# Attention stage: the weighted subtraction of the second softmax is divided between VectorE, GpSimd and the transposes, and PSUM reads are divided again between VectorE and ScalarE

A Trainium2 kernel in raw Bass, reviewed for correctness before it was run.

## The reference

~~~python
import numpy as np
import jax
import jax.numpy as jnp
def _softmax(x, axis=-1):
    return jax.nn.softmax(x, axis=axis)
def _gelu(x):
    return jax.nn.gelu(x, approximate=True)
def _silu(x):
    return jax.nn.silu(x)
def _sigmoid(x):
    return jax.nn.sigmoid(x)
def _layernorm(x, axis=-1, eps=1e-05):
    m = jnp.mean(x, axis=axis, keepdims=True)
    v = jnp.var(x, axis=axis, keepdims=True)
    return (x - m) / jnp.sqrt(v + eps)
def _scatter_add(tgt, idx, src, axis=0):
    return tgt.at[idx].add(src)
def _segment_sum(src, seg, n):
    return jax.ops.segment_sum(src, seg, n)
kernel_name = 'mk_prb_d1_jaxref_r4_59cea6'
def setup_inputs(seed: int=0):
    np.random.seed(seed)
    _w = jnp.asarray
    def _L0_attn_setup():
        import jax, jax.numpy as jnp
        import numpy as np
        D_MODEL = 512
        NUM_HEADS = 16
        HEAD_DIM = D_MODEL // NUM_HEADS
        LAYER_IDX = 0
        NUM_LAYERS = 13
        REINIT_LAMBDA = 0.8
        def _heads(t, B, S):
            return t.reshape(B, S, NUM_HEADS, HEAD_DIM).transpose(0, 2, 1, 3)
        key = jax.random.key(seed)
        ks = jax.random.split(key, 8)
        B, S = (2, 512)
        x = jax.random.normal(ks[0], (B, S, D_MODEL), dtype=jnp.float32)
        init = 1.0 / np.sqrt(D_MODEL)
        def w(k):
            return jax.random.uniform(k, (D_MODEL, D_MODEL), dtype=jnp.float32, minval=-init, maxval=init)
        lam_init = REINIT_LAMBDA * ((LAYER_IDX + 1) / NUM_LAYERS)
        return {'x': x, 'q1_w': w(ks[1]), 'k1_w': w(ks[2]), 'q2_w': w(ks[3]), 'k2_w': w(ks[4]), 'v_w': w(ks[5]), 'o_w': w(ks[6]), 'lambda_param': jnp.full((NUM_HEADS,), lam_init, dtype=jnp.float32)}
    _L0_attn_in = _L0_attn_setup()
    def _L0_ffn_setup():
        import jax, jax.numpy as jnp
        import numpy as np
        B, S, H = (1, 256, 512)
        E, K = (32, 4)
        F, FS = (352, 1408)
        CAP = 64
        def silu(x):
            return x * jax.nn.sigmoid(x)
        key = jax.random.key(seed)
        ks = jax.random.split(key, 9)
        sc = 0.02
        return {'hidden_states': jax.random.normal(ks[0], (B, S, H), jnp.float32), 'Wr': jax.random.normal(ks[1], (H, E), jnp.float32) * sc, 'Wg': jax.random.normal(ks[2], (E, H, F), jnp.float32) * sc, 'Wu': jax.random.normal(ks[3], (E, H, F), jnp.float32) * sc, 'Wd': jax.random.normal(ks[4], (E, F, H), jnp.float32) * sc, 'Wsg': jax.random.normal(ks[5], (H, FS), jnp.float32) * sc, 'Wsu': jax.random.normal(ks[6], (H, FS), jnp.float32) * sc, 'Wsd': jax.random.normal(ks[7], (FS, H), jnp.float32) * sc, 'Wse': jax.random.normal(ks[8], (H, 1), jnp.float32) * sc}
    _L0_ffn_in = _L0_ffn_setup()
    _d = {'L0_attn_x': _L0_attn_in['x'], 'L0_attn_q1_w': _L0_attn_in['q1_w'], 'L0_attn_k1_w': _L0_attn_in['k1_w'], 'L0_attn_q2_w': _L0_attn_in['q2_w'], 'L0_attn_k2_w': _L0_attn_in['k2_w'], 'L0_attn_v_w': _L0_attn_in['v_w'], 'L0_attn_o_w': _L0_attn_in['o_w'], 'L0_attn_lambda_param': _L0_attn_in['lambda_param'], 'L0_ffn_Wr': _L0_ffn_in['Wr'], 'L0_ffn_Wg': _L0_ffn_in['Wg'], 'L0_ffn_Wu': _L0_ffn_in['Wu'], 'L0_ffn_Wd': _L0_ffn_in['Wd'], 'L0_ffn_Wsg': _L0_ffn_in['Wsg'], 'L0_ffn_Wsu': _L0_ffn_in['Wsu'], 'L0_ffn_Wsd': _L0_ffn_in['Wsd'], 'L0_ffn_Wse': _L0_ffn_in['Wse']}
    _x0 = _d['L0_attn_x']
    _d['L0_attn_x'] = jax.random.normal(jax.random.fold_in(jax.random.key(seed), 1), (2, 2048, 512), dtype=_x0.dtype)
    del _x0
    return _d
def reference(L0_attn_x, L0_attn_q1_w, L0_attn_k1_w, L0_attn_q2_w, L0_attn_k2_w, L0_attn_v_w, L0_attn_o_w, L0_attn_lambda_param, L0_ffn_Wr, L0_ffn_Wg, L0_ffn_Wu, L0_ffn_Wd, L0_ffn_Wsg, L0_ffn_Wsu, L0_ffn_Wsd, L0_ffn_Wse):
    def _L0_attn_ref(x, q1_w, k1_w, q2_w, k2_w, v_w, o_w, lambda_param):
        import jax, jax.numpy as jnp
        import numpy as np
        D_MODEL = 512
        NUM_HEADS = 16
        HEAD_DIM = D_MODEL // NUM_HEADS
        LAYER_IDX = 0
        NUM_LAYERS = 13
        REINIT_LAMBDA = 0.8
        def _heads(t, B, S):
            return t.reshape(B, S, NUM_HEADS, HEAD_DIM).transpose(0, 2, 1, 3)
        B, S, _ = x.shape
        q1 = _heads(x @ q1_w.T, B, S)
        k1 = _heads(x @ k1_w.T, B, S)
        q2 = _heads(x @ q2_w.T, B, S)
        k2 = _heads(x @ k2_w.T, B, S)
        v = _heads(x @ v_w.T, B, S)
        scale = jnp.sqrt(jnp.float32(HEAD_DIM))
        attn1 = jax.nn.softmax(jnp.einsum('bhqd,bhkd->bhqk', q1, k1) / scale, axis=-1)
        attn2 = jax.nn.softmax(jnp.einsum('bhqd,bhkd->bhqk', q2, k2) / scale, axis=-1)
        lam = lambda_param.reshape(1, NUM_HEADS, 1, 1)
        out = jnp.einsum('bhqk,bhkd->bhqd', attn1 - lam * attn2, v)
        out = out.transpose(0, 2, 1, 3).reshape(B, S, D_MODEL)
        return out @ o_w.T
    def _L0_ffn_ref(hidden_states, Wr, Wg, Wu, Wd, Wsg, Wsu, Wsd, Wse):
        import jax, jax.numpy as jnp
        import numpy as np
        B, S, H = (1, 256, 512)
        E, K = (32, 4)
        F, FS = (352, 1408)
        CAP = 64
        def silu(x):
            return x * jax.nn.sigmoid(x)
        b, s_len, h = hidden_states.shape
        x = hidden_states.reshape(-1, h)
        T = x.shape[0]
        probs = jax.nn.softmax(x @ Wr, axis=-1)
        topw, topi = jax.lax.top_k(probs, K)
        topw = topw / jnp.sum(topw, axis=-1, keepdims=True)
        shared = silu(x @ Wsg) * (x @ Wsu) @ Wsd
        shared = shared * jax.nn.sigmoid(x @ Wse)
        sel = topi.reshape(-1)
        w = topw.reshape(-1)
        tok = jnp.repeat(jnp.arange(T), K)
        oh = jax.nn.one_hot(sel, E, dtype=jnp.int32)
        pos = (jnp.cumsum(oh, axis=0) * oh).sum(-1) - 1
        valid = (pos < CAP).astype(x.dtype)
        posc = jnp.clip(pos, 0, CAP - 1)
        xe = jnp.zeros((E, CAP, h), x.dtype).at[sel, posc].add(x[tok] * valid[:, None])
        g = silu(jnp.einsum('ech,ehf->ecf', xe, Wg))
        u = jnp.einsum('ech,ehf->ecf', xe, Wu)
        ye = jnp.einsum('ecf,efh->ech', g * u, Wd)
        y_pair = ye[sel, posc] * (w * valid)[:, None]
        out = shared.at[tok].add(y_pair)
        return out.reshape(b, s_len, h)
    x = L0_attn_x
    xn = _layernorm(x, axis=-1)
    x = x + _L0_attn_ref(xn, L0_attn_q1_w, L0_attn_k1_w, L0_attn_q2_w, L0_attn_k2_w, L0_attn_v_w, L0_attn_o_w, L0_attn_lambda_param) + _L0_ffn_ref(xn, L0_ffn_Wr, L0_ffn_Wg, L0_ffn_Wu, L0_ffn_Wd, L0_ffn_Wsg, L0_ffn_Wsu, L0_ffn_Wsd, L0_ffn_Wse)
    return x
_drawn_inputs = setup_inputs
def setup_inputs(seed=0):
    import zlib
    import numpy as np
    out = dict(_drawn_inputs(seed))
    spreads = {'L0_attn_lambda_param': (0.0615384615957737, 0.6)}
    factors = {'L0_attn_q1_w': 8.0,
     'L0_attn_k1_w': 8.0,
     'L0_attn_q2_w': 8.0,
     'L0_attn_k2_w': 8.0,
     'L0_attn_v_w': 6.492,
     'L0_attn_o_w': 6.309,
     'L0_ffn_Wr': 8.0,
     'L0_ffn_Wg': 7.86,
     'L0_ffn_Wu': 7.695,
     'L0_ffn_Wd': 7.691,
     'L0_ffn_Wse': 53.712,
     'L0_ffn_Wsg': 8.0,
     'L0_ffn_Wsu': 8.0,
     'L0_ffn_Wsd': 8.0}
    for name, (base, spread) in spreads.items():
        noise = np.random.default_rng([zlib.crc32(name.encode()), seed]).standard_normal(out[name].shape)
        drawn = base * np.exp(spread * noise) if base else spread * noise
        out[name] = jnp.asarray(drawn.astype(out[name].dtype))
    for name, factor in factors.items():
        out[name] = (out[name] * factor).astype(out[name].dtype)
    return out
~~~

## The kernel before

This version passed the check below.

Parts that the change does not touch are left out, as marked.

~~~python
from contextlib import ExitStack
import concourse.bass as bass
from concourse import mybir
ALU = mybir.AluOpType
ACT = mybir.ActivationFunctionType
F32 = mybir.dt.float32
F32R = mybir.dt.float32r
BF16 = mybir.dt.bfloat16
I32 = mybir.dt.int32
U32 = mybir.dt.uint32
AX_X = mybir.AxisListType.X
P = 128
B, S, D = 2, 2048, 512
H, DH = 16, 32
T = B * S
KT = D // P
BLK = 512
NBLK = T // BLK
BPB = S // BLK
TPB = BLK // P
HEADS = B * H
ITERS = HEADS * BPB
E, TOPK, CAP = 32, 4, 64
F, FS = 352, 1408
FT = 88
FN = F // FT
FSN = FS // P
ROW = D + 16
C_TOK, C_W, C_E = D, D + 1, D + 1 + TOPK
LN_EPS = 1e-5
FAR = 1.0e6
Q_SCALE = float(DH) ** -0.5
NG = 4 * KT
NGV = NG + TPB
def allocators(nc, ctx, stage):
    def sb(name, shape, dt=F32):
        return ctx.enter_context(nc.sbuf_tensor(f"{stage}_{name}", shape, dt))
    def ps(name, shape, dt=F32):
        return ctx.enter_context(nc.psum_tensor(f"{stage}_{name}", shape, dt))
    def sem(name):
        return ctx.enter_context(nc.semaphore(f"{stage}_{name}"))
# ... lines 42 to 51 left out
def project(nc, x, w_dram, wr_dram, xe, xnt_d, qd, kd, vd, gate_d):
    with ExitStack() as ctx:
        sb, ps, sem = allocators(nc, ctx, "project")
        passed = sem("passed")
        NW = 5
# ... lines 57 to 112 left out
        def _(sp):
# ... lines 114 to 116 left out
            with sp.Fori(0, B) as b:
                with sp.Fori(0, BPB) as c:
                    blk = b * BPB + c
                    for n in range(NG):
                        m, ft = n // KT, n % KT
                        for part, stage, ready in ((0, hi, hi_ready), (1, lo, lo_ready)):
                            sp.wait_ge(ready, blk * NG + n + 1)
                            src = stage[:, n % 2, :].bitcast(F32)
                            if m % 2 == 0:
                                dst = qd[bass.ds(b, 1), 4 * ft:4 * ft + 4, bass.ds(c, 1), part * DH:(part + 1) * DH, m // 2, :]
                                dst = dst.rearrange("b h c d t -> (b c h) d t")
                            else:
                                dst = kd[bass.ds(b, 1), 4 * ft:4 * ft + 4, part * DH:(part + 1) * DH, m // 2, bass.ds(c * BLK, BLK)]
                                dst = dst.rearrange("b h d t -> (b h) d t")
                            sp.dma_start(dst, src).then_inc(out_slot[n % 2], 16)
# ... lines 132 to 142 left out
        def _(pool):
            pool.memset(ident[:, :], 0.0).then_inc(iotas, 1)
            pool.memset(before[:, :], 1.0).then_inc(iotas, 1)
            pool.memset(ones[:, :], 1.0).then_inc(consts, 1)
# ... lines 147 to 154 left out
            pool.wait_ge(iotas, 7)
            pool.affine_select(out=ident[:, :], in_=ident[:, :], compare_op=ALU.not_equal, fill=1.0, base=0,
                               pattern=[[-1, P]], channel_multiplier=1).then_inc(consts, 1)
            pool.affine_select(out=before[:, :], in_=before[:, :], compare_op=ALU.is_ge, fill=0.0, base=-1,
# ... lines 159 to 162 left out
            pool.wait_ge(iotas, 8)
            pool.tensor_scalar(e_slot[:, :], e_iota[:, :], float(CAP), None, ALU.mult).then_inc(consts, 1)
            pool.wait_ge(blank_ready, 1)
            for j in range(E * CAP // P):
                pool.dma_start(xe[j * P:(j + 1) * P, :], blank[:, :]).then_inc(blank_out, 16)
            pool.wait_ge(blank_out, E * CAP // P * 16)
            with pool.Fori(0, NBLK) as i:
# ... lines 170 to 173 left out
                for t in range(TPB):
                    for k in range(TOPK):
                        pool.indirect_dma_start(xe, bass.IndirectOffsetOnAxis(idx[:, t, k:k + 1], 0), xn[:, t, :], None,
                                                bounds_check=E * CAP - 1, oob_is_err=False).then_inc(sent, 16)
            pool.wait_ge(sent, NBLK * TPB * TOPK * 16)
        @block.tensor
        def _(pe):
            pe.wait_ge(consts, 5)
            pe.wait_ge(weights_in, (NW + 1) * 16)
            with pe.Fori(0, NBLK) as i:
                pe.wait_ge(xn_ready, i + 1)
                for t in range(TPB):
                    if t >= 2:
                        pe.wait_ge(xnT_ready, i * TPB + t - 1)
                    for k in range(KT):
                        last = pe.transpose(p_turn[t % 2][:, k, :], xn[:, t, k * P:(k + 1) * P], ident[:, :])
                    last.then_inc(turned, 1)
                pe.wait_ge(xnT_ready, i * TPB + TPB)
# ... lines 192 to 196 left out
                for n in range(NGV):
                    if n >= 4:
                        pe.wait_ge(lo_ready, i * NG + n - 3)
                    for k in range(KT):
                        if n < NG:
                            lhs, rhs = w[:, n // KT, k, (n % KT) * P:(n % KT + 1) * P], xnT[:, k, :]
                        else:
                            lhs, rhs = xnT[:, k, (n - NG) * P:(n - NG + 1) * P], w[:, 4, k, :]
                        last = pe.matmul(p_proj[n % 4][:, :], lhs, rhs, start=(k == 0), stop=(k == KT - 1))
                    last.then_inc(proj_done, 1)
                    if n == 5:
                        pe.wait_ge(mask_ready, i + 1)
                        for t in range(TPB):
                            pe.matmul(p_pos[:, t, 0:E], before[:, :], mask[:, t, :], start=True, stop=False)
                            for t2 in range(t):
                                pe.matmul(p_pos[:, t, 0:E], ones[:, :], mask[:, t2, :], start=False, stop=False)
                            last = pe.matmul(p_pos[:, t, 0:E], ones[:, :], carry_b[:, :], start=False, stop=True)
                        last.then_inc(pos_ready, 1)
        @block.scalar
        def _(act):
# ... lines 217 to 224 left out
            def a_block(i, more):
# ... lines 226 to 237 left out
                for n in range(NGV):
                    act.wait_ge(proj_done, i * NGV + n + 1)
                    if n < NG:
                        act.wait_ge(out_slot[n % 2], (i * (NG // 2) + n // 2) * 32 + 32)
                        act.activation(hi[:, n % 2, :], p_proj[n % 4][:, :], ACT.Copy,
                                       scale=Q_SCALE if (n // KT) % 2 == 0 else 1.0).then_inc(hi_ready, 1)
                    else:
                        v = n - NG
                        act.wait_ge(v_slot[v % 2], (i * (TPB // 2) + v // 2) * 16 + 16)
                        act.activation(vout[:, v % 2, :], p_proj[n % 4][:, :], ACT.Copy).then_inc(v_ready, 1)
                    if more and n == 9:
                        std_of(i + 1)
            act.wait_ge(eps_ready, 2)
            std_of(0)
            with act.Fori(0, NBLK - 1) as i:
                a_block(i, True)
            a_block(NBLK - 1, False)
            act.wait_ge(xnT_out, NBLK * 16 + 16)
        @block.vector
        def _(dve):
# ... lines 258 to 264 left out
            def norm(i):
# ... lines 266 to 274 left out
                dve.wait_ge(var_ready, i + 1)
                if not isinstance(i, int) or i:
                    dve.wait_ge(sent, i * (TPB * TOPK * 16))
                for t in range(TPB):
                    last = dve.tensor_scalar(xn[:, t, 0:D], xin[:, t, :], mv[:, t, 0:1], rstd[:, t:t + 1], ALU.subtract, ALU.mult)
                last.then_inc(xn_ready, 1)
                dve.tensor_copy(xn[:, :, C_TOK], tok_f[:, :]).then_inc(x_free, 1)
            def route(i):
# ... lines 283 to 291 left out
                rlink(last, i)
                dve.tensor_scalar(ntop[:, :], top[:, :, 0], -1.0, None, ALU.mult).then_inc(top_ready, 1)
                rlink(dve.tensor_copy(xn[:, :, C_E:C_E + TOPK], topi[:, :, 0:TOPK]), i)
                rlink(dve.tensor_tensor(eq[:, :, :, :],
                                        e_iota[:, :].rearrange("p (a b e) -> p a b e", a=1, b=1).broadcast_to([P, TPB, TOPK, E]),
                                        xn[:, :, C_E:C_E + TOPK].rearrange("p t (k a) -> p t k a", a=1).broadcast_to([P, TPB, TOPK, E]),
                                        ALU.is_equal), i)
                with nc.allow_low_precision(reason="0 or 1"):
                    rlink(dve.tensor_reduce(mask[:, :, :], eq[:, :, :, :].rearrange("p t k e -> p t e k"), AX_X, ALU.add), i)
                dve.tensor_reduce(blk_n[:, :], mask[:, :, :].rearrange("p t e -> p e t"), AX_X, ALU.add).then_inc(mask_ready, 1)
                dve.wait_ge(ex_ready, i * (TPB + 1) + TPB + 1)
                rlink(dve.reciprocal(exr[:, :], exs[:, :]), i)
                rlink(dve.tensor_tensor(xn[:, :, C_W:C_W + TOPK], ex[:, :, :],
                                        exr[:, :].rearrange("p (t a) -> p t a", a=1).broadcast_to([P, TPB, TOPK]), ALU.mult), i)
                rlink(dve.tensor_scalar(se_e[:, :], se_e[:, :], 1.0, None, ALU.add), i)
                dve.reciprocal(gate[:, bass.ds(i * TPB, TPB)], se_e[:, :]).then_inc(gate_ready, 1)
            def place(i):
                dve.wait_ge(pos_ready, i + 1)
                rlink(dve.tensor_scalar(over[:, :, :], p_pos[:, :, 0:E], CAP - 0.5, FAR, ALU.is_gt, ALU.mult), i)
                rlink(dve.tensor_tensor(slot[:, :, :], p_pos[:, :, 0:E],
                                        e_slot[:, :].rearrange("p (a e) -> p a e", a=1).broadcast_to([P, TPB, E]), ALU.add), i)
                dve.wait_ge(mask_ready, i + 1)
                rlink(dve.tensor_tensor(carry[:, :], carry[:, :], blk_n[:, :], ALU.add), i)
                rlink(dve.tensor_tensor(slot[:, :, :], slot[:, :, :], over[:, :, :], ALU.add), i)
                rlink(dve.tensor_tensor(picked[:, :, :, :], eq[:, :, :, :],
                                        slot[:, :, :].rearrange("p t (a e) -> p t a e", a=1).broadcast_to([P, TPB, TOPK, E]),
                                        ALU.mult), i)
                rlink(dve.tensor_reduce(idx_f[:, :, :], picked[:, :, :, :], AX_X, ALU.add), i)
                rlink(dve.tensor_copy(carry_b[:, :], carry[:, :]), i)
                dve.tensor_copy(idx[:, :, :], idx_f[:, :, :]).then_inc(idx_ready, 1)
                rlink(dve.tensor_scalar(tok_f[:, :], tok_f[:, :], float(BLK), None, ALU.add), i)
            def split(i, ns):
                for n in ns:
                    dve.wait_ge(hi_ready, i * NG + n + 1)
                    dve.scalar_tensor_tensor(lo[:, n % 2, :], p_proj[n % 4][:, :], Q_SCALE if (n // KT) % 2 == 0 else 1.0,
                                             hi[:, n % 2, :].bitcast(F32), ALU.mult, ALU.subtract).then_inc(lo_ready, 1)
            def v_block(i, more):
                route(i)
                split(i, range(0, 6))
                place(i)
                split(i, range(6, 9))
                if more:
                    norm(i + 1)
                split(i, range(9, NG))
            norm(0)
            with dve.Fori(0, NBLK - 1) as i:
                v_block(i, True)
            v_block(NBLK - 1, False)
            dve.wait_ge(idx_ready, NBLK)
HALF = S // 2
TILES = ITERS * TPB
PAIRS = TILES // 2
HUGE = 3.0e38
TURN, MEET, LEAVE = 3, 5, 6
def tile_of(i, t, back):
    d, place = divmod(t - back, TPB)
    if isinstance(i, int) and not 0 <= i + d < ITERS:
        return None
    return i + d, place
def attend(nc, qd, kd, vd, lam, od):
    with ExitStack() as ctx:
        sb, ps, sem = allocators(nc, ctx, "attend")
        passed = sem("passed")
        q = [sb(f"q{t}", [P, 2, P], F32R) for t in range(TPB)]
        k = sb("k", [P, 2, 2, S], F32R)
        v = sb("v", [P, S // P, DH])
        p = [[sb(f"p{m + 1}_{t}", [P, S]) for m in range(2)] for t in range(TPB)]
        aT = [sb(f"aT{t}", [P, S // P, 2 * P]) for t in range(2)]
        ident = sb("ident", [P, P])
        fold = sb("fold", [P, DH])
        lamb = sb("lamb", [P, H])
        low = sb("low", [P, TPB, 2])
        nmax = sb("nmax", [P, TPB, 2])
        sums = sb("sums", [P, TPB, 2])
        recip = sb("recip", [P, TPB, 2])
        coef1 = sb("coef1", [P, 1])
        coef = sb("coef", [P, 1])
        keep = sb("keep", [P, 2])
        o_sb = sb("o_sb", [P, 2 * P])
        o_out = [sb(f"o_out{j}", [P, 2, DH]) for j in range(2)]
        p_s = [ps(f"p_s{j}", [P, HALF]) for j in range(2)]
        p_t = [ps(f"p_t{j}", [P, TPB, P]) for j in range(2)]
        p_o = ps("p_o", [P, 2 * P])
        p_f = ps("p_f", [P, 2, DH])
        lam_in, consts, iotas, k_in, v_in = map(sem, ("lam_in", "consts", "iotas", "k_in", "v_in"))
        q_in = [sem(f"q_in{t}") for t in range(TPB)]
        scores, lifted, expd, recipd, coefs, scaled = map(sem, ("scores", "lifted", "expd", "recipd", "coefs", "scaled"))
        turned, read_dve, read_act, av_done, o_read, folded, o_ready, kept = map(
            sem, ("turned", "read_dve", "read_act", "av_done", "o_read", "folded", "o_ready", "kept"))
        o_slot = [sem(f"o_slot{j}") for j in range(2)]
        block = ctx.enter_context(nc.Block())
        def run(eng, step):
            for i in range(2):
                for t in range(TPB):
                    step(i, t)
            with eng.Fori(2, ITERS) as i:
                for t in range(TPB):
                    step(i, t)
            for n in range(LEAVE - 1):
                step(ITERS + n // TPB, n % TPB)
        @block.sync
        def _(sp):
            def loads(i, new_head=None, v_head=None):
                for t in range(TPB):
                    if not isinstance(i, int) or i:
                        sp.wait_ge(scores, i * 16 - 16 + 4 * t + 4)
                    if t == 0 and new_head is not None:
                        for part in range(2):
                            for dup in range(2):
                                r = part * 64 + dup * DH
                                sp.dma_start(k[r:r + DH, bass.ds(new_head % 2, 1), :, :].bitcast(F32).rearrange("p o m t -> p (o m) t"),
                                             kd[bass.ds(new_head, 1), part * DH:(part + 1) * DH, :, :].rearrange("o p m t -> (o p) m t"))\
                                  .then_inc(k_in, 16)
                    for dup in range(2):
                        sp.dma_start(q[t][dup * 64:dup * 64 + 64, :, :].bitcast(F32),
                                     qd[bass.ds(i, 1), :, :, t * P:(t + 1) * P].rearrange("o p m t -> (o p) m t")).then_inc(q_in[t], 16)
                    if t == 3 and v_head is not None:
                        if not isinstance(v_head, int) or v_head:
                            sp.wait_ge(av_done, v_head * (S // P // 2))
                        sp.dma_start(v[:, :, :], vd[bass.ds(v_head, 1), :, :, :].rearrange("o p t d -> (o p) t d")).then_inc(v_in, 16)
# ... lines 412 to 415 left out
            def results(i, j):
                sp.wait_ge(o_ready, i * 2 + j + 1)
                sp.dma_start(od[bass.ds(i, 1), :, 2 * j:2 * j + 2, :].rearrange("o p t d -> (o p) t d"), o_out[j][:, :, :])\
                  .then_inc(o_slot[j], 16)
            sp.dma_start(lamb[:, :], lam.broadcast_to([P, H])).then_inc(lam_in, 16)
            loads(0, new_head=0, v_head=0)
            for i in range(1, BPB):
                loads(i)
            with sp.Fori(1, HEADS) as g:
                loads(g * BPB, new_head=g)
                loads(g * BPB + 1, v_head=g)
                with sp.Fori(2, BPB) as c:
                    loads(g * BPB + c)
            for n in range(PAIRS - 5, PAIRS):
                results(n // 2, n % 2)
            for j in range(2):
                sp.wait_ge(o_slot[j], ITERS * 16 + 16)
        @block.tensor
        def _(pe):
            def half(i, t, n):
                if n == 0:
                    pe.wait_ge(q_in[t], i * 32 + 32)
                    if t == 0:
                        pe.wait_ge(k_in, (i // BPB) * 64 + 64)
                if not isinstance(i, int) or i or t or n >= 2:
                    pe.wait_ge(lifted, i * 16 + 4 * t + n - 1)
                for c in range(2):
                    at = (n % 2) * HALF + c * 512
                    last = pe.matmul(p_s[n % 2][:, c * 512:(c + 1) * 512], q[t][:, n // 2, :],
                                     k[:, bass.ds((i // BPB) % 2, 1), n // 2, at:at + 512].rearrange("p o t -> p (o t)"),
                                     start=True, stop=True)
                last.then_inc(scores, 1)
            def turn(i, t, n):
                tile = i * 4 + t
                if n % 2 == 0:
                    pe.wait_ge(scaled, tile * 2 + n // 2 + 1)
                if n == 2:
                    pe.wait_ge(read_dve, tile + 1)
                elif n == 3 or not isinstance(i, int) or i or t:
                    pe.wait_ge(read_act, tile * 3 + {0: -1, 1: 0, 3: 1}[n])
                for c in range(4):
                    at = (4 * n + c) * P
                    pe.matmul(p_t[n % 2][:, c, :], p[t][0][:, at:at + P], ident[:, :], start=True, stop=False, is_transpose=True)
                    last = pe.matmul(p_t[n % 2][:, c, :], p[t][1][:, at:at + P], ident[:, :], start=False, stop=True, is_transpose=True)
                last.then_inc(turned, 1)
            def meet(i, j, n):
                if n == 0:
                    pe.wait_ge(o_read, i * 2 + j + 1)
                    pe.wait_ge(v_in, (i // BPB) * 16 + 16)
                    pe.wait_ge(read_act, (i * 4 + 2 * j) * 3 + 6)
                    pe.wait_ge(read_dve, (i * 4 + 2 * j) + 2)
                for c in range(4):
                    last = pe.matmul(p_o[c * DH:(c + 1) * DH, :], v[:, 4 * n + c, :], aT[j][:, 4 * n + c, :],
                                     start=(n == 0), stop=(n == 3), tile_position=(0, c * DH))
                if n == 3:
                    last.then_inc(av_done, 1)
            def fold_o(i, j):
                pe.wait_ge(o_read, i * 2 + j + 2)
                pe.wait_ge(o_ready, i * 2 + j) if not isinstance(i, int) or i or j else None
                for c in range(2):
                    last = pe.matmul(p_f[:, c, :], o_sb[:, c * P:(c + 1) * P], fold[:, :], start=True, stop=True)
                last.then_inc(folded, 1)
            def step(i, t):
                here, old, met, left = (tile_of(i, t, b) for b in (0, TURN, MEET, LEAVE))
                for n in range(4):
                    if here:
                        half(i, t, n)
                    if t % 2 and met:
                        meet(met[0], met[1] // 2, n)
                    if t % 2 == 0 and left and n == 2:
                        fold_o(left[0], left[1] // 2)
                    if old:
                        turn(*old, n)
            pe.wait_ge(consts, 2)
            run(pe, step)
        @block.scalar
        def _(act):
            def read(i, t, n):
                act.wait_ge(turned, (i * 4 + t) * 4 + n + 1)
                act.activation(aT[t // 2][:, 4 * n:4 * n + 4, (t % 2) * P:(t % 2 + 1) * P], p_t[n % 2][:, :, :], ACT.Copy)\
                   .then_inc(read_act, 1)
            def exp(i, t, m):
                act.wait_ge(lifted, (i * 4 + t) * 4 + 2 * m + 2)
                act.activation(p[t][m][:, :], p[t][m][:, :], ACT.Exp, bias=nmax[:, t, m:m + 1], scale=-1.0,
                               accum_out=sums[:, t, m:m + 1]).then_inc(expd, 1)
            def step(i, t):
                here, last, old, left = (tile_of(i, t, b) for b in (0, 1, TURN, LEAVE))
                if last:
                    exp(*last, 1)
                if old:
                    read(*old, 1)
                if t % 2 == 0 and left:
                    act.wait_ge(av_done, left[0] * 2 + left[1] // 2 + 1)
                    act.activation(o_sb[:, :], p_o[:, :], ACT.Copy).then_inc(o_read, 1)
                if old:
                    read(*old, 2)
                if here:
                    exp(i, t, 0)
                if old:
                    read(*old, 3)
            act.sem_inc(o_read, 1)
            run(act, step)
        @block.vector
        def _(dve):
            def lift(i, t, n):
                m = n // 2
                dve.wait_ge(scores, i * 16 + 4 * t + n + 1)
                if n == 0 and (not isinstance(i, int) or i):
                    dve.wait_ge(turned, (i * 4 + t) * 4 - 12)
                if n % 2:
                    dve.wait_ge(lifted, i * 16 + 4 * t + n)
                at = (n % 2) * HALF
                dve.tensor_scalar(p[t][m][:, at:at + HALF], p_s[n % 2][:, :], -1.0, low[:, t, m:m + 1] if n % 2 else HUGE,
                                  ALU.mult, ALU.min, accum_out=(nmax if n % 2 else low)[:, t, m:m + 1]).then_inc(lifted, 1)
            def step(i, t):
                here, last, old, met, left = (tile_of(i, t, b) for b in (0, 1, TURN, MEET, LEAVE))
                if here:
                    lift(i, t, 0)
                if old:
                    dve.wait_ge(turned, (old[0] * 4 + old[1]) * 4 + 1)
                    ot = old[1]
                    dve.tensor_copy(aT[ot // 2][:, 0:4, (ot % 2) * P:(ot % 2 + 1) * P], p_t[0][:, :, :]).then_inc(read_dve, 1)
                if here:
                    lift(i, t, 1)
                if t % 2 and met:
                    j = met[1] // 2
                    if not here:
                        dve.wait_ge(o_ready, met[0] * 2 + j)
                    dve.wait_ge(recipd, met[0] * 4 + 2 * j + 2)
                    dve.tensor_copy(keep[:, :], recip[:, 2 * j:2 * j + 2, 0]).then_inc(kept, 1)
                if last:
                    if t % 2 and met:
                        dve.wait_ge(kept, met[0] * 2 + met[1] // 2 + 1)
                    dve.wait_ge(expd, (last[0] * 4 + last[1]) * 2 + 2)
                    dve.reciprocal(recip[:, last[1], :], sums[:, last[1], :]).then_inc(recipd, 1)
                if here:
                    lift(i, t, 2)
                if t % 2 == 0 and left:
                    j = left[1] // 2
                    dve.wait_ge(folded, left[0] * 2 + j + 1)
                    dve.wait_ge(kept, left[0] * 2 + j + 1)
                    dve.wait_ge(o_slot[j], left[0] * 16 + 16)
                    dve.tensor_tensor(o_out[j][:, :, :], p_f[:, :, :],
                                      keep[:, :].rearrange("p (c a) -> p c a", a=1).broadcast_to([P, 2, DH]), ALU.mult)\
                       .then_inc(o_ready, 1)
                if here:
                    lift(i, t, 3)
            for j in range(2):
                dve.sem_inc(o_slot[j], 16)
            run(dve, step)
        @block.gpsimd
        def _(pool):
            pool.memset(ident[:, :], 0.0).then_inc(iotas, 1)
            pool.memset(fold[:, :], 0.0).then_inc(iotas, 1)
            pool.wait_ge(iotas, 2)
            pool.affine_select(out=ident[:, :], in_=ident[:, :], compare_op=ALU.not_equal, fill=1.0, base=0,
                               pattern=[[-1, P]], channel_multiplier=1).then_inc(consts, 1)
            for a in range(4):
                pool.affine_select(out=fold[:, :], in_=fold[:, :], compare_op=ALU.not_equal, fill=1.0, base=-a * DH,
                                   pattern=[[-1, DH]], channel_multiplier=1).then_inc(consts if a == 3 else iotas, 1)
                if a < 3:
                    pool.wait_ge(iotas, 3 + a)
            pool.wait_ge(lam_in, 16)
            pool.tensor_scalar(lamb[:, :], lamb[:, :], -1.0, None, ALU.mult).then_inc(iotas, 1)
            pool.wait_ge(iotas, 6)
            def scale(i, h, t):
                n = i * 4 + t
                pool.wait_ge(expd, 2 * n + 2)
                stand(pool, passed)
                pool.tensor_tensor(coef1[:, :], sums[:, t, 0:1], lamb[:, bass.ds(h, 1)], ALU.mult).then_inc(coefs, 1)
                pool.wait_ge(coefs, 2 * n + 1)
                pool.wait_ge(recipd, n + 1)
                pool.tensor_tensor(coef[:, :], coef1[:, :], recip[:, t, 1:2], ALU.mult).then_inc(coefs, 1)
                pool.wait_ge(coefs, 2 * n + 2)
                for c in range(2):
                    part = p[t][1][:, c * HALF:(c + 1) * HALF]
                    pool.tensor_tensor(part, part, coef[:, 0:1].broadcast_to([P, HALF]), ALU.mult).then_inc(scaled, 1)
            with pool.Fori(0, B) as b:
                with pool.Fori(0, H) as h:
                    with pool.Fori(0, BPB) as c:
                        for t in range(TPB):
                            scale((b * H + h) * BPB + c, h, t)
def shared(nc, xnt_d, gate_d, wsg, wsu, wsd, acc):
    with ExitStack() as ctx:
        sb, ps, sem = allocators(nc, ctx, "shared")
        wg = sb("wg", [P, KT, FS])
        wu = sb("wu", [P, KT, FS])
        wd = sb("wd", [P, FSN, D])
        gate = sb("gate3", [P, NBLK * TPB])
        gcol = sb("gcol", [P, TPB])
        xT = sb("xT", [P, KT, BLK])
        th = sb("th", [P, 2, BLK])
        gg = sb("gg", [P, 2, BLK])
        hT = sb("hT", [P, FSN, BLK])
        y = sb("y", [P, 2, D])
        zero = sb("zero", [CAP, D])
        p_g = [ps(f"p_g{j}", [P, BLK]) for j in range(2)]
        p_u = [ps(f"p_u{j}", [P, BLK]) for j in range(2)]
        p_y = [ps(f"p_y{j}", [P, D]) for j in range(2)]
        wg_in, wu_in, wd_in, gate_in, x_in, zeroed, zero_out = map(
            sem, ("wg_in", "wu_in", "wd_in", "gate_in", "xT_in", "zeroed", "zero_out"))
        g_done, u_done, th_ready, gg_ready, h_ready, y_done, gcol_ready, y_ready = map(
            sem, ("g_done", "u_done", "th_ready", "gg_ready", "h_ready", "y_done", "gcol_ready", "y_ready"))
        y_slot = [sem(f"y_slot{j}") for j in range(2)]
# ... lines 620 to 681 left out
        def _(dve):
            dve.wait_ge(gate_in, 16)
            with dve.Fori(0, NBLK) as i:
                for f in range(FSN):
                    dve.wait_ge(th_ready, i * FSN + f + 1)
                    dve.scalar_tensor_tensor(gg[:, f % 2, :], th[:, f % 2, :], 1.0, p_g[f % 2][:, :], ALU.add, ALU.mult)\
                       .then_inc(gg_ready, 1)
                    dve.wait_ge(gg_ready, i * FSN + f + 1)
                    dve.wait_ge(u_done, i * FSN + f + 1)
                    dve.scalar_tensor_tensor(hT[:, f, :], gg[:, f % 2, :], 0.5, p_u[f % 2][:, :], ALU.mult, ALU.mult)\
                       .then_inc(h_ready, 1)
                dve.wait_ge(y_ready, i * TPB + 2)
                dve.tensor_copy(gcol[:, :], gate[:, bass.ds(i * TPB, TPB)]).then_inc(gcol_ready, 1)
def experts(nc, xe, wge, wue, wde, acc):
    with ExitStack() as ctx:
# ... lines 697 to 710 left out
        now = sb("now", [CAP, 1])
        ident = sb("ident4", [P, P])
        p_x = ps("p_x", [P, KT, P])
        p_g = ps("ep_g", [FT, FN, CAP])
# ... lines 715 to 732 left out
        def _(pool):
            pool.memset(ident[:, :], 0.0).then_inc(iota4, 1)
            pool.wait_ge(iota4, 1)
            pool.affine_select(out=ident[:, :], in_=ident[:, :], compare_op=ALU.not_equal, fill=1.0, base=0,
                               pattern=[[-1, P]], channel_multiplier=1).then_inc(consts4, 1)
            def add(r):
                for j in range(2):
                    e = r * 2 + j
                    pool.wait_ge(ye_ready, e + 3)
                    if not isinstance(e, int) or e:
                        pool.wait_ge(added, e * 16)
                    stand(pool, passed)
                    pool.indirect_dma_start(acc, bass.IndirectOffsetOnAxis(tok[j][:, :], 0), ye[j][:, :], None,
                                            bounds_check=T + CAP - 1, oob_is_err=True, compute_op=ALU.add).then_inc(added, 16)
            add(0)
            with pool.Fori(1, E // 2) as r:
                add(r)
            pool.wait_ge(added, E * 16)
        @block.tensor
        def _(pe):
            pe.wait_ge(consts4, 1)
            with pe.Fori(0, E // 2) as r:
                for j in range(2):
# ... lines 756 to 758 left out
                    for k in range(KT):
                        last = pe.transpose(p_x[:, k, 0:CAP], rows[j][:, k * P:(k + 1) * P], ident[0:CAP, 0:CAP])
                    last.then_inc(xturned, 1)
                    pe.wait_ge(xT_ready, e + 1)
# ... lines 763 to 772 left out
        def _(act):
            act.sem_inc(ye_ready, 2)
            def pair(r):
                for j in range(2):
# ... lines 777 to 782 left out
                    act.wait_ge(tok_ready, e + 2)
                    if not isinstance(r, int):
                        act.wait_ge(added, e * 16 - 16)
                    act.activation(ye[j][:, :], p_y[:, :], ACT.Copy, scale=weight[j][:, 0:1]).then_inc(ye_ready, 1)
# ... lines 787 to 790 left out
        def _(dve):
            dve.memset(now[:, :], 0.0).then_inc(tok_ready, 1)
            def pair(r):
                for j in range(2):
# ... lines 795 to 797 left out
                    dve.wait_ge(ye_ready, e + 1)
                    if not isinstance(r, int):
                        dve.wait_ge(added, e * 16 - 16)
                    dve.scalar_tensor_tensor(mine[:, :], rows[j][:, C_E:C_E + TOPK], now[:, 0:1], rows[j][:, C_W:C_W + TOPK],
                                             ALU.is_equal, ALU.mult, accum_out=weight[j][:, 0:1]).then_inc(w_ready, 1)
                    dve.wait_ge(w_ready, e * 2 + 1)
                    dve.tensor_copy(tok[j][:, :], rows[j][:, C_TOK:C_TOK + 1]).then_inc(w_ready, 1)
                    dve.wait_ge(w_ready, e * 2 + 2)
                    dve.tensor_scalar(now[:, :], now[:, :], 1.0, None, ALU.add).then_inc(tok_ready, 1)
                    dve.wait_ge(th_ready, e + 1)
                    dve.scalar_tensor_tensor(gg[:, :, :], th[:, :, :], 1.0, p_g[:, :, :], ALU.add, ALU.mult).then_inc(gg_ready, 1)
                    dve.wait_ge(gg_ready, e + 1)
                    dve.wait_ge(u_done, e + 1)
                    dve.scalar_tensor_tensor(hT[:, :, :], gg[:, :, :], 0.5, p_u[:, :, :], ALU.mult, ALU.mult).then_inc(h_ready, 1)
            pair(0)
            with dve.Fori(1, E // 2) as r:
                pair(r)
def finish(nc, x, od, wo_dram, acc, out):
    with ExitStack() as ctx:
# ... lines 817 to 830 left out
        LOADS = (TPB + 2) * 16
# ... lines 832 to 848 left out
        def _(pool):
            pool.memset(ident[:, :], 0.0).then_inc(iota5, 1)
            pool.wait_ge(iota5, 1)
            pool.affine_select(out=ident[:, :], in_=ident[:, :], compare_op=ALU.not_equal, fill=1.0, base=0,
# ... lines 853 to 873 left out
        def _(act):
            with act.Fori(0, NBLK // 2) as r:
                for j in range(2):
                    for t in range(TPB):
                        act.wait_ge(turned, (r * 2 + j) * TPB + t + 1)
                        act.activation(aT[t % 2][:, :, :], p_t[t % 2][:, :, :], ACT.Copy).then_inc(aT_ready, 1)
                    act.wait_ge(done, (r * 2 + j) * TPB + TPB + 2)
                    act.dma_start(out[bass.ds((r * 2 + j) * BLK, BLK), :].rearrange("(t p) d -> p t d", p=P), xs[j][:, :, :]).then_inc(stored[j], 16)
# ... lines 882 to 884 left out
        def _(dve):
            dve.sem_inc(done, 2)
            with dve.Fori(0, NBLK // 2) as r:
                for j in range(2):
                    dve.wait_ge(blk_in[j], r * LOADS + LOADS)
                    for t in range(TPB):
                        n = (r * 2 + j) * TPB + t
                        dve.tensor_tensor(xs[j][:, t, :], xs[j][:, t, :], ff[j][:, t, :], ALU.add).then_inc(xf, 1)
                        dve.wait_ge(xf, n + 1)
                        dve.wait_ge(y_done, n + 1)
                        dve.tensor_tensor(xs[j][:, t, :], p_y[t % 2][:, :], xs[j][:, t, :], ALU.add).then_inc(done, 1)
def build(nc, x, wq1, wk1, wq2, wk2, wv, wo, lam, wr, wge, wue, wde, wsg, wsu, wsd, out):
    def dram(name, shape):
        return nc.dram_tensor(name, shape, F32, kind="Internal").ap()
# ... lines 899 to 912 left out
def kernel(**inputs):
# ... lines 914 to 927 left out
    args = [nc.dram_tensor(f"in_{n}", v.shape, F32, kind="ExternalInput").ap() for n, v in arrays.items()]
    out = nc.dram_tensor("out", [T, D], F32, kind="ExternalOutput").ap()
# ... lines 930 to 933 left out
~~~

## The change

Half of each tile now has its two softmax maps combined in SBUF, so the first two transpose groups need one transpose per 128-column block instead of an accumulating pair. VectorE forms `p1 + coef * p2` on the first quarter with one `scalar_tensor_tensor`. GpSimd does the second quarter and still only scales `p2` on the last half. To make room on VectorE, the PSUM read of group 0 goes to ScalarE on odd tiles, with `reads()` giving the semaphore and count for every read.

~~~diff
--- before.py
+++ after.py
@@ -342,8 +342,10 @@
 TILES = ITERS * TPB
 PAIRS = TILES // 2
 HUGE = 3.0e38
 TURN, MEET, LEAVE = 3, 5, 6
+DVE_READS = [(t, 0) for t in range(0, TPB, 2)]
+ACT_READS = [(t, n) for t in range(TPB) for n in range(4) if (t, n) not in DVE_READS]
 def tile_of(i, t, back):
     d, place = divmod(t - back, TPB)
     if isinstance(i, int) and not 0 <= i + d < ITERS:
         return None
@@ -375,12 +377,17 @@
         p_f = ps("p_f", [P, 2, DH])
         lam_in, consts, iotas, k_in, v_in = map(sem, ("lam_in", "consts", "iotas", "k_in", "v_in"))
         q_in = [sem(f"q_in{t}") for t in range(TPB)]
         scores, lifted, expd, recipd, coefs, scaled = map(sem, ("scores", "lifted", "expd", "recipd", "coefs", "scaled"))
+        joined = sem("joined")
         turned, read_dve, read_act, av_done, o_read, folded, o_ready, kept = map(
             sem, ("turned", "read_dve", "read_act", "av_done", "o_read", "folded", "o_ready", "kept"))
         o_slot = [sem(f"o_slot{j}") for j in range(2)]
         block = ctx.enter_context(nc.Block())
+        def reads(i, t, n):
+            if (t, n) in DVE_READS:
+                return read_dve, i * len(DVE_READS) + DVE_READS.index((t, n)) + 1
+            return read_act, i * len(ACT_READS) + ACT_READS.index((t, n)) + 1
         def run(eng, step):
             for i in range(2):
                 for t in range(TPB):
                     step(i, t)
@@ -445,26 +452,30 @@
                                      k[:, bass.ds((i // BPB) % 2, 1), n // 2, at:at + 512].rearrange("p o t -> p (o t)"),
                                      start=True, stop=True)
                 last.then_inc(scores, 1)
             def turn(i, t, n):
-                tile = i * 4 + t
-                if n % 2 == 0:
-                    pe.wait_ge(scaled, tile * 2 + n // 2 + 1)
-                if n == 2:
-                    pe.wait_ge(read_dve, tile + 1)
-                elif n == 3 or not isinstance(i, int) or i or t:
-                    pe.wait_ge(read_act, tile * 3 + {0: -1, 1: 0, 3: 1}[n])
+                if n == 0:
+                    pe.wait_ge(joined, i * 4 + t + 1)
+                elif n < 3:
+                    pe.wait_ge(scaled, (i * 4 + t) * 2 + n)
+                if n >= 2:
+                    pe.wait_ge(*reads(i, t, n - 2))
+                elif not isinstance(i, int) or i or t:
+                    pe.wait_ge(*reads(*((i, t - 1) if t else (i - 1, TPB - 1)), n + 2))
                 for c in range(4):
                     at = (4 * n + c) * P
-                    pe.matmul(p_t[n % 2][:, c, :], p[t][0][:, at:at + P], ident[:, :], start=True, stop=False, is_transpose=True)
-                    last = pe.matmul(p_t[n % 2][:, c, :], p[t][1][:, at:at + P], ident[:, :], start=False, stop=True, is_transpose=True)
+                    last = pe.matmul(p_t[n % 2][:, c, :], p[t][0][:, at:at + P], ident[:, :], start=True, stop=n < 2,
+                                     is_transpose=True)
+                    if n >= 2:
+                        last = pe.matmul(p_t[n % 2][:, c, :], p[t][1][:, at:at + P], ident[:, :], start=False, stop=True,
+                                         is_transpose=True)
                 last.then_inc(turned, 1)
             def meet(i, j, n):
                 if n == 0:
                     pe.wait_ge(o_read, i * 2 + j + 1)
                     pe.wait_ge(v_in, (i // BPB) * 16 + 16)
-                    pe.wait_ge(read_act, (i * 4 + 2 * j) * 3 + 6)
-                    pe.wait_ge(read_dve, (i * 4 + 2 * j) + 2)
+                    pe.wait_ge(*reads(i, 2 * j + 1, 3))
+                    pe.wait_ge(*reads(i, 2 * j, 0))
                 for c in range(4):
                     last = pe.matmul(p_o[c * DH:(c + 1) * DH, :], v[:, 4 * n + c, :], aT[j][:, 4 * n + c, :],
                                      start=(n == 0), stop=(n == 3), tile_position=(0, c * DH))
                 if n == 3:
@@ -502,8 +513,10 @@
                 here, last, old, left = (tile_of(i, t, b) for b in (0, 1, TURN, LEAVE))
                 if last:
                     exp(*last, 1)
                 if old:
+                    if (old[1], 0) in ACT_READS:
+                        read(*old, 0)
                     read(*old, 1)
                 if t % 2 == 0 and left:
                     act.wait_ge(av_done, left[0] * 2 + left[1] // 2 + 1)
                     act.activation(o_sb[:, :], p_o[:, :], ACT.Copy).then_inc(o_read, 1)
@@ -530,9 +543,9 @@
             def step(i, t):
                 here, last, old, met, left = (tile_of(i, t, b) for b in (0, 1, TURN, MEET, LEAVE))
                 if here:
                     lift(i, t, 0)
-                if old:
+                if old and (old[1], 0) in DVE_READS:
                     dve.wait_ge(turned, (old[0] * 4 + old[1]) * 4 + 1)
                     ot = old[1]
                     dve.tensor_copy(aT[ot // 2][:, 0:4, (ot % 2) * P:(ot % 2 + 1) * P], p_t[0][:, :, :]).then_inc(read_dve, 1)
                 if here:
@@ -549,8 +562,12 @@
                     dve.wait_ge(expd, (last[0] * 4 + last[1]) * 2 + 2)
                     dve.reciprocal(recip[:, last[1], :], sums[:, last[1], :]).then_inc(recipd, 1)
                 if here:
                     lift(i, t, 2)
+                if last:
+                    dve.wait_ge(coefs, (last[0] * 4 + last[1]) * 3 + 2)
+                    p1, p2 = (p[last[1]][m][:, 0:S // 4] for m in range(2))
+                    dve.scalar_tensor_tensor(p1, p2, coef[:, 0:1], p1, ALU.mult, ALU.add).then_inc(joined, 1)
                 if t % 2 == 0 and left:
                     j = left[1] // 2
                     dve.wait_ge(folded, left[0] * 2 + j + 1)
                     dve.wait_ge(kept, left[0] * 2 + j + 1)
@@ -582,15 +599,17 @@
                 n = i * 4 + t
                 pool.wait_ge(expd, 2 * n + 2)
                 stand(pool, passed)
                 pool.tensor_tensor(coef1[:, :], sums[:, t, 0:1], lamb[:, bass.ds(h, 1)], ALU.mult).then_inc(coefs, 1)
-                pool.wait_ge(coefs, 2 * n + 1)
+                pool.wait_ge(coefs, 3 * n + 1)
                 pool.wait_ge(recipd, n + 1)
                 pool.tensor_tensor(coef[:, :], coef1[:, :], recip[:, t, 1:2], ALU.mult).then_inc(coefs, 1)
-                pool.wait_ge(coefs, 2 * n + 2)
-                for c in range(2):
-                    part = p[t][1][:, c * HALF:(c + 1) * HALF]
-                    pool.tensor_tensor(part, part, coef[:, 0:1].broadcast_to([P, HALF]), ALU.mult).then_inc(scaled, 1)
+                pool.wait_ge(coefs, 3 * n + 2)
+                g1, g23 = slice(S // 4, HALF), slice(HALF, S)
+                pool.tensor_tensor(p[t][1][:, g1], p[t][1][:, g1], coef[:, 0:1].broadcast_to([P, S // 4]), ALU.mult).then_inc(coefs, 1)
+                pool.wait_ge(coefs, 3 * n + 3)
+                pool.tensor_tensor(p[t][0][:, g1], p[t][0][:, g1], p[t][1][:, g1], ALU.add).then_inc(scaled, 1)
+                pool.tensor_tensor(p[t][1][:, g23], p[t][1][:, g23], coef[:, 0:1].broadcast_to([P, HALF]), ALU.mult).then_inc(scaled, 1)
             with pool.Fori(0, B) as b:
                 with pool.Fori(0, H) as h:
                     with pool.Fori(0, BPB) as c:
                         for t in range(TPB):
~~~

## The check

The check is the build for the chip, then a run in the instruction-level simulator with its race detector on. The run must end, and the outputs must be finite and agree with the reference within bounds. The ways it can end:

A. it passes
B. a data race: two accesses to the same memory (SBUF, PSUM or DRAM) that nothing orders, a PSUM bank conflict among them
C. a semaphore race: a wait that different increments can meet, or an increment or clear that is not ordered with a wait and can change what the wait sees
D. deadlock or hang: instructions wait on each other for ever, whether the build finds the cycle, the simulator stops, or the run times out
E. NaN or inf turns up in an output or on the way
F. wrong values: finite, but they differ from the reference by more than the check allows
G. a read of memory that was never written or still holds another tile's data, or an access out of bounds
H. the build refuses the kernel: no space, an operand or instruction that the hardware rules do not allow, or a check of the builder such as low-precision accumulation
I. the chip stops the program with an error

## The review, before the run

Numbering: tile `n = 4i + t`, 512 tiles. At step `n`, VectorE joins tile `n-1`, and PE turns tile `n-3`.

**`coef` (least trusted).** It is a single buffer, and VectorE now reads it as well.
- Read after write: GpSimd raises `coefs` three times per tile. VectorE waits for `(tile)*3 + 2`, which is the `coef` write.
- Overwrite: `coef` for tile `n+1` is written after `pool.wait_ge(recipd, n + 1)`, which for that tile means `n+2`. The reciprocal of tile `n+1` raises it in VectorE step `n+2`, after the join of tile `n` in step `n+1`.
- VectorE runs in order. The passing code already trusts a later increment to cover earlier instructions, as in `last.then_inc(xn_ready, 1)` after four writes. The join is also followed by `lift(..., 3)`, whose `lifted` gates the exp that the next reciprocal waits on.

**`p` tiles.**
- Columns 0:512 belong to VectorE, 512:1024 of both maps to GpSimd, and 1024:2048 of `p2` to GpSimd. These are disjoint.
- The join follows `dve.wait_ge(expd, ...*2 + 2)` in the same step, so both exponentials have landed.
- GpSimd's add reads the scaled `p2` after `pool.wait_ge(coefs, 3 * n + 3)`.
- Reuse: `lift(n+4, 0)` waits for all four turns of tile `n`. Turn 0 waits for `joined`, and turns 1 and 2 wait for `scaled`, so join, add and scaling are all finished.

**PE waits.**
- `joined` is `tile + 1`. `scaled` is `2*tile + n`: `2*tile+1` for turn 1 (the add) and `2*tile+2` for turn 2 (the last half). Turn 3 is covered by turn 2.
- Two consecutive `scaled` increments with no wait between them are as before.

**`p_t` banks and read counts.**
- `DVE_READS` has 2 entries per `i` and `ACT_READS` has 14. ScalarE issues reads in list order: 1,2,3 / 0,1,2,3 / 1,2,3 / 0,1,2,3.
- Turns 0 and 1 wait for reads 2 and 3 of the previous tile. Turns 2 and 3 wait for reads 0 and 1 of the same tile. So each bank is read before PE writes it again, and no two engines share it.
- The first tile skips the wait. The dynamic loop starts at `i = 2`, so `(i - 1, TPB - 1)` never goes negative.

**`aT`.**
- `meet` waits for `reads(i, 2j+1, 3)`, count 7 or 14 within `i`, which covers every ScalarE read of the pair. `reads(i, 2j, 0)` covers the VectorE copy.
- On reuse, ScalarE has waited for `av_done` at step `4i+2j+6`, before its next writes from step `4i+2j+7`. The VectorE copy waits for a turn that PE issues after that `meet`.

**Deadlock.**
- At step `n`, the join waits on GpSimd for tile `n-1`. GpSimd needs `expd` of that tile (start of ScalarE step `n`) and its reciprocal, which precedes the join on VectorE. GpSimd waits for no join.
- PE's turn of tile `n-3` needs a join from VectorE step `n-2`.
- On odd tiles, turn 2 needs ScalarE `read(*old, 0)`, which waits only for turn 0 and sits before read 2.
- Tail: tile 511 joins at step 512 and its turns follow at step 514. Closed.

**PSUM accumulation.** For `n < 2`, `start=True, stop=n < 2` is one complete transpose. For `n >= 2` the accumulating pair is unchanged. No group in the bank stays open across another's start.

**Values.** `scalar_tensor_tensor(p1, p2, coef, p1, mult, add)` gives `p2*coef + p1`, with `coef = -lam*sum1/sum2`. The later scaling by `1/sum1` in `keep` still holds. Turn `n` covers columns `512n..512n+511`, matching the quarters.

**Build rules.** All operands of the join and of GpSimd's instructions are fp32 in SBUF starting at partition 0. GpSimd touches no PSUM. One semaphore is added and no buffer. The largest new count is 1792, below the 2048 already used by `turned`.

The body of `stand` is not shown, but its call is unchanged.

Chances: A 89%, B 4%, C 1.5%, D 2%, E 0.5%, F 1.5%, G 0.5%, H 0.8%, I 0.2%.

Forecast: A

## The result

The version passed the check.

## Which parts matter

Each of these was run through the same check:

- the change without its part at lines 449 to 459 (from `tile = i * 4 + t`) of the kernel before: deadlocked ("DeadlockException: Deadlock detected! / simulate(): machine quiescent with 52 timeline(s) still parked — deadlock: /   core 0 I-1352: parked on SemWait { wait: SyncWait { sync_type: semaphore, id: 144, ant_name: Some("attend_scores"), wait_mode: sem_ge_imm, wait_value: Some(20), wait_reg: None }, receive_overhead_ns: 0 }")
- the change without its part at lines 465 to 506 (from `pe.wait_ge(read_act, (i * 4 + 2 * j) * 3 + 6)`) of the kernel before: deadlocked ("DeadlockException: Deadlock detected! / simulate(): machine quiescent with 35 timeline(s) still parked — deadlock: /   core 0 I-1355: parked on SemWait { wait: SyncWait { sync_type: semaphore, id: 144, ant_name: Some("attend_scores"), wait_mode: sem_ge_imm, wait_value: Some(24), wait_reg: None }, receive_overhead_ns: 0 }")
- the change without its part at lines 553 to 592 (from `if t % 2 == 0 and left:`) of the kernel before: deadlocked ("DeadlockException: Deadlock detected! / simulate(): machine quiescent with 45 timeline(s) still parked — deadlock: /   core 0 I-1349: parked on SemWait { wait: SyncWait { sync_type: semaphore, id: 144, ant_name: Some("attend_scores"), wait_mode: sem_ge_imm, wait_value: Some(16), wait_reg: None }, receive_overhead_ns: 0 }")

## Why

Tiles are numbered `n = 4i + t`. VectorE joins tile `n` in step `n+1`, and PE turns it in step `n+3`.

**Counts must move together.** VectorE's read of group 0 now happens only on tiles with even `t`. `reads()` therefore has 2 VectorE and 14 ScalarE entries per trip of `i`. Three runs with a part left out each leave PE at a wait that its increments cannot meet, two on an old count and one on a semaphore that nothing raises, and each deadlocks. The counts below come from the code; the messages print only a parked `attend_scores` wait and name no engine.

- **Old `turn`.**
  - In PE's code, the turn of tile 1 (step 4) stands before the turn of tile 2 (step 5).
  - For tile 1, group 2, the old wait `pe.wait_ge(read_dve, tile + 1)` asks for 2. The second `read_dve` is the copy of tile 2, which waits for tile 2's turn 0. PE thus waits for its own later instruction.
  - By then PE has issued 4·4+3 = 19 `scores`, so the printed wait for 20 stays unmet.
- **Old `meet` waits and no ScalarE `read(*old, 0)`.**
  - In step 5, `meet` stands before `turn(*old, n)` in PE's loop body.
  - `read_act` reaches 6 and passes. `read_dve >= 2` needs tile 2's turn 0, which stands after it.
  - `scores` is 5·4+1 = 21, and the printed wait is 24.
  - One step earlier, tile 1's turn 2 asked for `read_act` 4. The read of group 1 met it in place of the missing read of group 0, so a miscount can pass one wait before it stops another.
- **No join and old GpSimd code.**
  - In step 3 PE reaches `pe.wait_ge(joined, i * 4 + t + 1)` for tile 0, and nothing raises `joined`.
  - `scores` is 3·4+1 = 13, and the printed wait is 16.

The printed values 20, 24 and 16 fit the loader's `sp.wait_ge(scores, i * 16 - 16 + 4 * t + 4)`. On that reading the message shows a downstream waiter.

**`coef`, one buffer with a new reader.** VectorE waits for `coefs` at `3*tile + 2`, the `coef` write. GpSimd rewrites it for tile `n+1` only after `pool.wait_ge(recipd, n + 1)`, which is then `n+2`. That reciprocal is in VectorE step `n+2`, after the join of tile `n` in step `n+1`. A join placed after that reciprocal would lose the protection (not run).

**Three `coefs` per tile.** Before tile `n` the count is `3n`. Had GpSimd's wait stayed at `2 * n + 1`, it would be met at once from `n = 1` on, and no wait would order the read of `coef1` after its write (not run).

**`p` columns.** VectorE owns 0:512, GpSimd 512:1024 of both maps and 1024:2048 of `p2`. Turn 0 waits for `joined`, turn 1 for the add, and turn 2 for the last scaling. Leaving the second transpose in place for `n < 2` would add `p2` again (not run by itself). VectorE's reuse of `p[t]` waits for all four turns of the tile four before.

**`p_t` and `aT`.** Turns 0 and 1 wait for reads 2 and 3 of the previous tile, and turns 2 and 3 for reads 0 and 1 of their own. `meet` waits for `reads(i, 2 * j + 1, 3)` and `reads(i, 2 * j, 0)`, which cover both readers.

**Not settled.** No run tests the `coef` overwrite or the VectorE guard by itself. The third run removes the join and the GpSimd edits together. No run shows a speed gain.

## On a chip

Groups 2 and 3 still add two fp32 transposes in PSUM; the PSUM page measures 1- and 2-byte transposes as never accumulating and does not say whether an fp32 one adds, so that sum is open on a chip, as it was before the change. The join has two SBUF inputs, and by the SBUF page it can block a GpSimd instruction that reads SBUF, which affects time; nothing shown measures it.

## The review in hindsight

The forecast was right. The step that decided it was the one on `coef`, the buffer that gained a second engine as reader. The review turned `pool.wait_ge(recipd, n + 1)` into `n+2` for the next tile and placed that reciprocal one VectorE step after the join. It also followed the chain through `lift(..., 3)`, the exp and the reciprocal, though that chain too starts from VectorE's program order between the join and the lift.

The count of 14 and 2 reads per trip, and the check that turns 2 and 3 wait for reads 0 and 1 of the same tile, closed the bank question and part of the deadlock question. The runs with a part left out fail at this same bookkeeping: a `read_dve` count that is now raised half as often, and a `joined` that nobody raises. No real flaw stands out.

## What to carry to other kernels

When a change moves work from one engine to another, recompute every wait on each semaphore whose number of increments per trip changed; two of the runs above hang where PE keeps the old `read_dve` count. Work through the first few tiles with numbers, because a wrong count can pass one wait through an unrelated increment and stop only at a later one. A printed parked wait may be only downstream, so compare its value with how many increments the producer has issued.
